# A change to a kernel

A Trainium2 kernel in raw Bass. Each change is traced through the code before it is run; then its result is given, and at the end why.

## The inputs

From the reference program:

~~~python
kernel_name = 'mk_conv_preact_d1_conv_nhwc256_90a124'
_drawn_inputs = setup_inputs
def setup_inputs(seed: int = 0):
    np.random.seed(seed)
    _w = jnp.asarray
    def _rec_inputs():
        import jax
        import jax.numpy as jnp
        _gk = jax.random.key(seed)
        x = -0.0003929 + 0.9999 * jax.random.normal(jax.random.fold_in(_gk, 1), (16, 64, 64, 256), jnp.float32)
        return x
    x = _rec_inputs()
    def _L0_conv_setup():
        import jax, jax.numpy as jnp
        import numpy as np
        B, H, W, C = (16, 64, 64, 256)
        key = jax.random.key(seed)
        k1, k2, k3 = jax.random.split(key, 3)
        x = jax.random.normal(k1, (B, H, W, C), dtype=jnp.float32)
        W_qkv = jax.random.normal(k2, (C, 3 * C), dtype=jnp.float32) / np.sqrt(C)
        W_out = jax.random.normal(k3, (C, C), dtype=jnp.float32) / np.sqrt(C)
        b_out = jnp.zeros((C,), dtype=jnp.float32)
        return {'x': x, 'W_qkv': W_qkv, 'W_out': W_out, 'b_out': b_out}
    _L0_conv_all = _L0_conv_setup()
    _L0_conv_in = {k: v for k, v in _L0_conv_all.items() if k in ('W_qkv', 'W_out', 'b_out', )}
    del _L0_conv_all
    return {
        "x": x,
        "L0_conv_W_qkv": _L0_conv_in["W_qkv"],
        "L0_conv_W_out": _L0_conv_in["W_out"],
        "L0_conv_b_out": _L0_conv_in["b_out"],
    }
def setup_inputs(seed=0):
    import zlib
    import numpy as np
    out = dict(_drawn_inputs(seed))
    spreads = {'L0_conv_b_out': (0.0, 0.1)}
    factors = {}
    for name, (base, spread) in spreads.items():
        noise = np.random.default_rng([zlib.crc32(name.encode()), seed]).standard_normal(out[name].shape)
        drawn = base * np.exp(spread * noise) if base else spread * noise
        out[name] = jnp.asarray(drawn.astype(out[name].dtype))
    for name, factor in factors.items():
        out[name] = (out[name] * factor).astype(out[name].dtype)
    return out
~~~

## The kernel

This version passes the check below. Parts that the changes do not touch are left out, as marked.

~~~python
from contextlib import ExitStack
import concourse.bass as bass
from concourse import mybir
ALU = mybir.AluOpType
ACT = mybir.ActivationFunctionType
AX_X = mybir.AxisListType.X
F32 = mybir.dt.float32
F32R = mybir.dt.float32r
P = 128
GROUPS = 32
EPS = 1e-5
TILES = 4
CH = TILES * P
NCH = 8
HALF = NCH // 2
DOUBLED = (0, 1, 2)
EMIT_ORDER = (3, 4, 5, 6, 7, 0, 1, 2)
X_SLOTS = 4
E_SLOTS = 3
S_SLOTS = 4
O_SLOTS = 2
XS_AFTER = {0: (4, 8), 2: (8, 12), 3: (12, 16)}
FIRST_XT = (8, 11, 15)
POOL_LOW = 3
def build(nc: bass.Bass, xt: bass.AP, xn: bass.AP, w: bass.AP, b_out: bass.AP, out: bass.AP):
    B, _, _, CB, _ = xt.shape
    C = CB * P
    GC = C // GROUPS
# ... lines 29 to 33 left out
    with ExitStack() as ctx:
        def sb(name, shape, dt=F32):
            return ctx.enter_context(nc.sbuf_tensor(name, shape, dt))
        def psum(name, shape):
            return ctx.enter_context(nc.psum_tensor(name, shape, F32))
        def sem(name):
            return ctx.enter_context(nc.semaphore(name))
        XT = NCH + len(DOUBLED)
        xt_hi = sb("xt_hi", [P, XT, CB, CH], F32R)
        with nc.sbuf_tensor("xt_raw", [P, XT, CB, CH], F32) as xt_raw:
            pass
        xt_lo = sb("xt_lo", [P, XT, CB, CH], F32R)
        with nc.sbuf_tensor("e_raw", [P, NCH, TILES, C], F32) as e_raw:
            pass
        e_lo = sb("e_lo", [P, NCH, TILES, C], F32R)
        e_hi = sb("e_hi", [P, E_SLOTS, TILES, C], F32R)
        x_hi = sb("x_hi", [P, X_SLOTS, TILES, C + 2], F32R)
        with nc.sbuf_tensor("x_raw", [P, X_SLOTS, TILES, C], F32) as x_raw:
            pass
        x_lo = sb("x_lo", [P, X_SLOTS, TILES, C], F32R)
        xs = sb("xs", [P, S_SLOTS, CH])
        with nc.sbuf_tensor("w_setup", [P, 2, CB, C], F32) as w_setup:
            pass
        o_stage = sb("o_stage", [P, O_SLOTS, CB, CH])
        wv_t, wo = w_setup[:, 0], w_setup[:, 1]
        wk = sb("wk", [P, CB, C])
        wk_hi = sb("wk_hi", [P, CB, C], F32R)
        with nc.sbuf_tensor("u_last", [P, CB, C], F32) as u_last:
            pass
        wk_lo = sb("wk_lo", [P, CB, C], F32R)
        with nc.sbuf_tensor("wq_t", [P, CB, C], F32) as wq_t:
            pass
        wq_lo = sb("wq_lo", [P, CB, C], F32R)
        wq_hi = sb("wq_hi", [P, CB, C], F32R)
        wvo_hi = sb("wvo_hi", [P, CB, C], F32R)
        wvo_lo = sb("wvo_lo", [P, CB, C], F32R)
        wq_sum = sb("wq_sum", [P, C])
        b_col = sb("b_col", [P, CB])
        neg_half = sb("neg_half", [P, CB])
        one_col = sb("one_col", [P, 1])
        zero_eye = sb("zero_eye", [P, 3 * P])
        ident = zero_eye[:, P:2 * P]
        eye = [zero_eye[:, P:3 * P], zero_eye[:, 0:2 * P]]
        grp = sb("grp", [P, P])
        mx = sb("mx", [P, C])
        with nc.sbuf_tensor("acc", [P, CB, C], F32) as acc:
            pass
        acc_lo = sb("acc_lo", [P, CB, C], F32R)
        m_full = acc
        acc_hi = sb("acc_hi", [P, CB, C], F32R)
        m_hi = acc_hi
        with nc.sbuf_tensor("u_sb", [P, CB, C], F32) as u_sb:
            pass
        u_lo = sb("u_lo", [P, CB, C], F32R)
        u_hi = sb("u_hi", [P, CB, C], F32R)
        m_lo = u_lo
        bn = sb("bn", [P, CB, NCH, 6])
        mv = sb("mv", [P, CB, 2])
        dev = sb("dev", [P, CB])
        var2 = sb("var2", [P, CB])
        var_eps = sb("var_eps", [P, CB])
        neg_mean = sb("neg_mean", [P, 2, CB])
        rstd = sb("rstd", [P, 2, CB])
        m_blk = sb("m_blk", [P, 2, CB])
        m_blk_hi = sb("m_blk_hi", [P, 2, CB], F32R)
        m_blk_lo = sb("m_blk_lo", [P, 2, CB], F32R)
        ident_r = sb("ident_r", [P, P], F32R)
        nm_parts = sb("nm_parts", [P, CB, 2], F32R)
        bias_hi = sb("bias_hi", [P, CB])
        wait_holder = sb("wait_holder", [P, 1])
        m_all = sb("m_all", [P, CB])
        dm = sb("dm", [P, 2, CB])
        alpha = sb("alpha", [P, 2, CB])
        z0 = sb("z0", [P, CB])
        z = sb("z", [P, CB])
        rz = sb("rz", [P, CB])
        b_mean = sb("b_mean", [P, CB])
        bias = sb("bias", [P, CB])
        ps_k = psum("ps_k", [P, 2, 2, 2 * C])
        ps_g0 = psum("ps_g0", [P, CB, CH])
        ps_e = psum("ps_e", [P, CB, CH])
        ps_g = (ps_g0, ps_e)
# ... lines 116 to 119 left out
        b_loaded = sem("b_loaded")
        xt_loaded = [sem(f"xt_loaded{j}") for j in range(NCH)]
        x_loaded = [sem(f"x_loaded{s}") for s in range(X_SLOTS)]
        xs_loaded = [sem(f"xs_loaded{s}") for s in range(S_SLOTS)]
        stored = [sem(f"stored{s}") for s in range(O_SLOTS)]
        last_stored = sem("last_stored")
        filled = sem("filled")
        consts_ready = sem("consts_ready")
        setup_ps = sem("setup_ps")
        setup_sb = sem("setup_sb")
        bn_done = sem("bn_done")
        mv_ready = sem("mv_ready")
        mean_ps = sem("mean_ps")
        mean_read = sem("mean_read")
        var2_ready = sem("var2_ready")
        var_ps = sem("var_ps")
        var_eps_ready = sem("var_eps_ready")
        rstd_ready = sem("rstd_ready")
        wk_hi_ready = sem("wk_hi_ready")
        wk_ready = sem("wk_ready")
        xt_hi_ready = sem("xt_hi_ready")
        xt_lo_ready = sem("xt_lo_ready")
        x_hi_ready = sem("x_hi_ready")
        x_lo_ready = sem("x_lo_ready")
        k_ps = sem("k_ps")
        k_out = sem("k_out")
        max_done = sem("max_done")
        t_ps = sem("t_ps")
        m_blk_ready = sem("m_blk_ready")
        m_blk_hi_ready = sem("m_blk_hi_ready")
        m_blk_lo_ready = sem("m_blk_lo_ready")
        ident_r_ready = sem("ident_r_ready")
        nm_hi_ready = sem("nm_hi_ready")
        nm_parts_ready = sem("nm_parts_ready")
# ... lines 154 to 186 left out
        def slot(j, parity):
            return NCH + DOUBLED.index(j) if parity and j in DOUBLED else j
        def images(engine, period):
            for b in range(B):
                period(b, b % 2, b < B - 1, b < B - 2)
        def e_lo_count(b, j):
            return b * NCH + j + 1 - POOL_LOW
        def stats_psum(b, which):
            return ps_k[:, 0, 0, C + which * CB:C + (which + 1) * CB] if b == 1 else ps_k[:, 1, which, 0:CB]
        def max_psum(b, blk):
            return ps_e if b == 0 and blk == 0 else (ps_g0, ps_k[:, 0])[blk]
        def combined(b):
            return (u_sb, m_hi, m_lo) if b < B - 1 else (u_last, wk_hi, wk_lo)
        def late(b, u, h):
            return b == B - 2 and CB * u + h >= CB * NCH - 3
        LATE = ((NCH - 2, 1), (NCH - 1, 0), (NCH - 1, 1))
        block = ctx.enter_context(nc.Block())
        @block.sync
        def _(sp):
            def row(ap, n):
                return ap[bass.ds(n, 1)].rearrange("a p n -> (a p) n")
            def load_xt(b, parity, j):
                sp.dma_start(xt_raw[:, slot(j, parity)].rearrange("p c n -> p (c n)"),
                             row(xt_chunks, b * NCH + j)).then_inc(xt_loaded[j], 16)
            def load_x(b, j):
                sp.dma_start(x_raw[:, j % X_SLOTS].rearrange("p t c -> p (t c)"),
                             row(xn_chunks, b * NCH + j)).then_inc(x_loaded[j % X_SLOTS], 16)
            def load_xs(b, q):
                src = xt_halves[bass.ds(b * NCH + q // CB, 1)][:, :, q % CB, :].rearrange("a p n -> (a p) n")
                sp.dma_start(xs[:, q % S_SLOTS, :], src).then_inc(xs_loaded[q % S_SLOTS], 16)
            def store_last():
                for h in range(CB):
                    sp.wait_ge(o_ready, B * (CB * NCH) - CB + h + 1)
                    sp.dma_start(out_chunks[bass.ds((B - 1) * NCH + EMIT_ORDER[NCH - 1], 1), :, h, :].rearrange("a p n -> (a p) n"),
                                 o_stage[:, (NCH - 1) % O_SLOTS, h, :]).then_inc(last_stored, 16)
            def store(b, u):
                sp.wait_ge(o_ready, b * (CB * NCH) + CB * u + CB)
                sp.dma_start(out_chunks[bass.ds(b * NCH + EMIT_ORDER[u], 1)].rearrange("a p h n -> (a p) h n"),
                             o_stage[:, u % O_SLOTS]).then_inc(stored[u % O_SLOTS], 16)
# ... lines 226 to 269 left out
                    if more2 and u in XS_AFTER:
                        for q in range(*XS_AFTER[u]):
                            sp.wait_ge(bn_done, b * (NCH * CB) + 2 * NCH * CB + q - S_SLOTS + 1)
                            load_xs(b + 2, q)
            images(sp, period)
            for k in range(O_SLOTS):
                sp.wait_ge(stored[k], 16 * (B * NCH // O_SLOTS - (k == (NCH - 1) % O_SLOTS)))
            sp.wait_ge(last_stored, 16 * CB)
        @block.gpsimd
        def _(pool):
            nc.gpsimd.memset(one_col[:], 1.0).then_inc(consts_ready, 1)
            nc.gpsimd.memset(neg_half[:], -0.5).then_inc(consts_ready, 1)
            nc.gpsimd.memset(x_hi[:].bitcast(F32)[:, :, :, C:C + 2], 1.0).then_inc(consts_ready, 1)
            nc.gpsimd.memset(zero_eye[:], 0.0).then_inc(filled, 1)
            pool.wait_ge(filled, 1)
            nc.gpsimd.affine_select(out=ident, in_=ident, compare_op=ALU.not_equal, fill=1.0, base=0,
                                    pattern=[[-1, P]], channel_multiplier=1).then_inc(consts_ready, 1)
            nc.gpsimd.memset(grp[:], 1.0 / GC).then_inc(filled, 1)
            pool.wait_ge(filled, 2)
            g3 = grp[:].rearrange("p (g i) -> p g i", i=GC)
            nc.gpsimd.affine_select(out=g3, in_=g3, compare_op=ALU.is_ge, fill=0.0, base=0,
                                    pattern=[[-GC, P // GC], [0, GC]], channel_multiplier=1).then_inc(filled, 1)
            pool.wait_ge(filled, 3)
            nc.gpsimd.affine_select(out=g3, in_=g3, compare_op=ALU.is_ge, fill=0.0, base=GC - 1,
                                    pattern=[[GC, P // GC], [0, GC]], channel_multiplier=-1).then_inc(consts_ready, 1)
            def xt_low(b, parity, j, first=False):
                pool.wait_ge(xt_hi_ready, b * NCH + (j + 1))
                if first:
                    pool.wait_ge(bn_done, CB * (j + 1))
                s = slot(j, parity)
                nc.gpsimd.tensor_tensor(xt_lo[:, s], xt_raw[:, s], xt_hi[:, s].bitcast(F32),
                                        ALU.subtract).then_inc(xt_lo_ready, 1)
            def x_low(b, j):
                pool.wait_ge(x_hi_ready, b * NCH + (j + 1))
                s = j % X_SLOTS
                nc.gpsimd.tensor_tensor(x_lo[:, s], x_raw[:, s], x_hi[:, s, :, 0:C].bitcast(F32),
                                        ALU.subtract).then_inc(x_lo_ready, 1)
            def first_e_low(j):
                pool.wait_ge(e_ready, j + 1)
                nc.gpsimd.tensor_tensor(e_lo[:, j], e_raw[:, j], e_hi[:, j % E_SLOTS].bitcast(F32),
                                        ALU.subtract).then_inc(e_lo_first, 1)
            def rstd_of(b, parity):
                pool.wait_ge(var_eps_ready, b + 1)
                nc.gpsimd.tensor_tensor(rstd[:, parity], var_eps[:], neg_half[:], ALU.pow).then_inc(rstd_ready, 1)
            for j in range(5):
                xt_low(0, 0, j, first=True)
            rstd_of(0, 0)
            pool.wait_ge(wk_ready, 1)
            for j in range(5, NCH):
                xt_low(0, 0, j, first=True)
            for j in range(X_SLOTS):
                x_low(0, j)
            pool.wait_ge(setup_sb, 3)
            nc.gpsimd.tensor_tensor(wq_lo[:], wq_t[:], wq_hi[:].bitcast(F32), ALU.subtract).then_inc(wq_lo_ready, 1)
            for j in range(POOL_LOW):
                first_e_low(j)
# ... lines 326 to 345 left out
            images(pool, period)
        @block.tensor
        def _(pe):
            def k_mm(parity, j, t, ws, xs_, c, start, stop):
                return nc.tensor.matmul(ps_k[:, j % 2, t // 2, (t % 2) * C:(t % 2 + 1) * C],
                                        (xt_hi, xt_lo)[xs_][:, slot(j, parity), c, t * P:(t + 1) * P],
                                        (wk_hi, wk_lo)[ws][:, c, :],
                                        start=start, stop=stop, skip_group_check=True)
            def keys_high(b, parity, j, t0, t1):
                if t0 == 0:
                    pe.wait_ge(xt_hi_ready, b * NCH + (j + 1))
                    if j == 0:
                        pe.wait_ge(wk_ready, b + 1)
                    if j >= 2:
                        pe.wait_ge(max_done, b * (TILES * NCH) + TILES * (j - 1))
                for t in range(t0, t1):
                    for ws in (0, 1):
                        for c in range(CB):
                            k_mm(parity, j, t, ws, 0, c, t % 2 == 0 and ws == 0 and c == 0, False)
            def first_keys_high():
                pe.wait_ge(xt_hi_ready, 1)
                for ws in (0, 1):
                    for t in range(TILES):
                        for c in range(CB):
                            if t == 0:
                                pe.wait_ge((wk_hi_ready, wk_ready)[ws], 1)
                            k_mm(0, 0, t, ws, 0, c, t % 2 == 0 and ws == 0 and c == 0, False)
            def keys_low(b, parity, j, t0, t1):
                pe.wait_ge(xt_lo_ready, b * NCH + (j + 1))
                for t in range(t0, t1):
                    for c in range(CB):
                        last = k_mm(parity, j, t, 0, 1, c, False, c == CB - 1)
                    if t % 2 == 1:
                        last.then_inc(k_ps, 1)
            def keys(b, parity, j):
                keys_high(b, parity, j, 0, TILES)
                keys_low(b, parity, j, 0, TILES)
            def keys_tiles(b, parity, j, t0, t1):
                for t in range(t0, t1):
                    keys_high(b, parity, j, t, t + 1)
                    keys_low(b, parity, j, t, t + 1)
            def turn_max(b, blk):
                to = max_psum(b, blk)
                pe.wait_ge(max_done, b * (TILES * NCH) + TILES * HALF * (blk + 1))
                for d in range(CB):
                    last = nc.tensor.transpose(to[:, 0, d * P:(d + 1) * P], mx[:, d * P:(d + 1) * P], ident)
                last.then_inc(t_ps, 1)
            def spread_max(b, blk):
                to = max_psum(b, blk)
                if b == 0 and blk == 0:
                    pe.wait_ge(ident_r_ready, 1)
                for part, ready in ((m_blk_hi, m_blk_hi_ready), (m_blk_lo, m_blk_lo_ready)):
                    pe.wait_ge(ready, b * 2 + (blk + 1))
                    for d in range(CB):
                        last = nc.tensor.matmul(to[:, 1, d * P:(d + 1) * P],
                                                part[:, blk, d:d + 1].broadcast_to([P, P]), ident_r[:],
                                                start=(part is m_blk_hi and d == 0), stop=(part is m_blk_lo),
                                                skip_group_check=True)
                last.then_inc(bc_ps, 1)
            def stats_mean(b):
                pe.wait_ge(mv_ready, b + 1)
                nc.tensor.matmul(stats_psum(b, 0), grp[:], mv[:, :, 0], start=True, stop=True).then_inc(mean_ps, 1)
            def stats_var(b):
                pe.wait_ge(var2_ready, b + 1)
                nc.tensor.matmul(stats_psum(b, 1), grp[:], var2[:], start=True, stop=True).then_inc(var_ps, 1)
            def gather_high(b, j):
                pe.wait_ge(e_hi_ready, b * NCH + (j + 1))
                if b == 0 and j == 0:
                    pe.wait_ge(wvo_lo_ready, 1)
                elif j == (HALF if b == 0 else 0):
                    pe.wait_ge(sub_done, b * NCH + HALF)
                if j == HALF and not (isinstance(b, int) and b == 0):
                    pe.wait_ge(o_ready, b * (CB * NCH) - (len(LATE) if b == B - 1 else 0))
                pe.wait_ge(x_lo_ready, b * NCH + (j + 1))
                for t in range(TILES):
                    for d in range(CB):
                        w_ = e_hi[:, j % E_SLOTS, t, d * P:(d + 1) * P]
                        nc.tensor.matmul(ps_g[j // HALF][:, d, 0:C + 2], w_, x_hi[:, j % X_SLOTS, t, :],
                                         start=(j % HALF == 0 and t == 0), stop=False, skip_group_check=True)
                        nc.tensor.matmul(ps_g[j // HALF][:, d, 0:C], w_, x_lo[:, j % X_SLOTS, t, :],
                                         start=False, stop=False, skip_group_check=True)
            def gather_low(b, j):
                if b == 0 and j < POOL_LOW:
                    pe.wait_ge(e_lo_first, j + 1)
                else:
                    pe.wait_ge(e_lo_ready, e_lo_count(b, j))
                for t in range(TILES):
                    for d in range(CB):
                        last = nc.tensor.matmul(ps_g[j // HALF][:, d, 0:C + 2], e_lo[:, j, t, d * P:(d + 1) * P],
                                                x_hi[:, j % X_SLOTS, t, :], start=False,
                                                stop=(j % HALF == HALF - 1 and t == TILES - 1),
                                                skip_group_check=True)
                last.then_inc(g_ps, 1)
            def gather(b, j):
                gather_high(b, j)
                gather_low(b, j)
            def combine_u(b):
                _, hi, _ = combined(b)
                for c in range(CB):
                    for d in range(CB):
# ... lines 446 to 449 left out
                        for w_ in (wq_hi, wq_lo):
                            nc.tensor.matmul(ps_g0[:, c, 0:C], hi[:, d, c * P:(c + 1) * P], w_[:, d, :],
                                             start=(d == 0 and w_ is wq_hi), stop=False, skip_group_check=True)
                for c in range(CB):
                    for d in range(CB):
                        if c == 0:
                            pe.wait_ge(acc_lo_ready, b * CB + (d + 1))
                        last = nc.tensor.matmul(ps_g0[:, c, 0:C], acc_lo[:, d, c * P:(c + 1) * P], wq_hi[:, d, :],
                                                start=False, stop=(d == CB - 1), skip_group_check=True)
                    last.then_inc(u_ps, 1)
            def combine_m(b):
                _, _, lo = combined(b)
                for i in range(CB):
                    for c in range(CB):
                        if i == 0:
                            pe.wait_ge(u_hi_ready, b * CB + (c + 1))
                        for w_ in (wvo_hi, wvo_lo):
                            nc.tensor.matmul(ps_g0[:, i, 0:C], u_hi[:, c, i * P:(i + 1) * P], w_[:, c, :],
                                             start=(c == 0 and w_ is wvo_hi), stop=False, skip_group_check=True)
                for i in range(CB):
                    for c in range(CB):
                        if i == 0:
                            pe.wait_ge(u_lo_ready, b * CB + (c + 1))
                        last = nc.tensor.matmul(ps_g0[:, i, 0:C], lo[:, c, i * P:(i + 1) * P], wvo_hi[:, c, :],
                                                start=False, stop=(c == CB - 1), skip_group_check=True)
                    last.then_inc(m_ps, 1)
            def bias_sum(b):
                pe.wait_ge(nm_parts_ready, b + 1)
                _, hi, lo = combined(b)
                for h in range(CB):
                    for part in (hi, lo):
                        for c in range(CB):
                            last = nc.tensor.matmul(ps_g0[:, 0, 2 * h:2 * h + 2], part[:, c, h * P:(h + 1) * P],
                                                    nm_parts[:, c, :], start=(h == 0 and part is hi and c == 0),
                                                    stop=(part is lo and c == CB - 1), skip_group_check=True)
                last.then_inc(bias_ps, 1)
            def out_psum(b, u, h):
                if late(b, u, h):
                    return (ps_k[:, 1, 0, :], ps_k[:, 1, 1, :], ps_k[:, 0, 0, :])[LATE.index((u, h))]
                return ps_e[:, h, :]
            def emit_high(b, parity, u, h):
                if late(b, u, h):
                    pe.wait_ge(max_done, B * (TILES * NCH))
                    pe.wait_ge(sub_done, B * NCH)
                elif u > 0:
                    pe.wait_ge(o_ready, b * (CB * NCH) + (CB * (u - 1) + h + 1))
                elif h == 0:
                    pe.wait_ge(m_hi_ready, b + 1)
                _, hi, _ = combined(b)
                s = slot(EMIT_ORDER[u], parity)
                for n, x_ in enumerate((xt_hi, xt_lo)):
                    for c in range(CB):
                        nc.tensor.matmul(out_psum(b, u, h), hi[:, c, h * P:(h + 1) * P], x_[:, s, c, :],
                                         start=(n == 0 and c == 0), stop=False, skip_group_check=True)
            def emit_low(b, parity, u, h):
                if u == 0 and h == 0:
                    pe.wait_ge(m_lo_ready, b + 1)
                _, _, lo = combined(b)
                s = slot(EMIT_ORDER[u], parity)
                for c in range(CB):
                    last = nc.tensor.matmul(out_psum(b, u, h), lo[:, c, h * P:(h + 1) * P], xt_hi[:, s, c, :],
                                            start=False, stop=(c == CB - 1), skip_group_check=True)
                last.then_inc(e_ps, 1)
            def emit(b, parity, u):
                for h in range(CB):
                    if not late(b, u, h):
                        emit_high(b, parity, u, h)
                        emit_low(b, parity, u, h)
            def emit_late(b, parity, i):
                emit_high(b, parity, *LATE[i])
                emit_low(b, parity, *LATE[i])
            pe.wait_ge(consts_ready, 5)
            stats_mean(0)
            stats_var(0)
            pe.wait_ge(wvo_loaded, 32)
            def values_out(c):
                for e in range(CB):
                    last = nc.tensor.matmul(ps_g0[:, c, 0:C], wv_t[:, e, c * P:(c + 1) * P], wo[:, e, :],
                                            start=(e == 0), stop=(e == CB - 1))
                last.then_inc(setup_ps, 1)
            values_out(0)
            first_keys_high()
            keys_low(0, 0, 0, 0, TILES)
            for j in range(1, HALF):
                keys(0, 0, j)
            values_out(1)
            pe.wait_ge(wq_loaded, 16)
            for d in range(CB):
                last = nc.tensor.matmul(ps_e[:, 1, 0:C], one_col[:].broadcast_to([P, P]), wq_t[:, d, :],
                                        start=(d == 0), stop=(d == CB - 1))
            last.then_inc(setup_ps, 1)
            keys(0, 0, 4)
            turn_max(0, 0)
            keys(0, 0, 5)
            pe.wait_ge(setup_sb, 2)
            spread_max(0, 0)
            for j in range(6, NCH):
                keys(0, 0, j)
            def period(b, parity, more, more2):
                n, np_ = b + 1, 1 - parity
                gather_high(b, 0)
                turn_max(b, 1)
                if more and b:
                    stats_mean(n)
                gather_low(b, 0)
                gather_high(b, 1)
                spread_max(b, 1)
                if more and b:
# ... lines 558 to 598 left out
        def _(act):
            def xt_high(b, parity, j):
                act.wait_ge(xt_loaded[j], b * 16 + 16)
                s = slot(j, parity)
                nc.scalar.activation(xt_hi[:, s], xt_raw[:, s], ACT.Copy).then_inc(xt_hi_ready, 1)
            def x_high(b, j):
                act.wait_ge(x_loaded[j % X_SLOTS], b * 32 + 16 * (j // X_SLOTS) + 16)
                s = j % X_SLOTS
                nc.scalar.activation(x_hi[:, s, :, 0:C], x_raw[:, s], ACT.Copy).then_inc(x_hi_ready, 1)
            def keys_out(b, j, h):
                act.wait_ge(k_ps, b * (2 * NCH) + (2 * j + h + 1))
                nc.scalar.activation(e_raw[:, j, 2 * h:2 * h + 2, :].rearrange("p t c -> p (t c)"),
                                     ps_k[:, j % 2, h, :], ACT.Copy).then_inc(k_out, 1)
            def exps(b, j):
                act.wait_ge(sub_done, b * NCH + (j + 1))
                if j >= E_SLOTS:
                    act.wait_ge(g_ps, b * NCH + (j - E_SLOTS + 1))
                nc.scalar.activation(e_hi[:, j % E_SLOTS], e_raw[:, j], ACT.Exp).then_inc(e_hi_ready, 1)
                if j > HALF:
                    act.wait_ge(e_lo_ready, e_lo_count(b, j - 1))
                if j == HALF and 0 < b < B - 1:
                    act.wait_ge(var_eps_ready, b + 2)
                to = ps_exp if j >= HALF else e_raw[:, j].rearrange("p t c -> p (t c)")
                nc.scalar.activation(to, e_raw[:, j].rearrange("p t c -> p (t c)"), ACT.Exp).then_inc(e_ready, 1)
            def scales(b):
                act.wait_ge(dm_ready, b + 1)
                nc.scalar.activation(alpha[:], dm[:], ACT.Exp).then_inc(alpha_ready, 1)
            def wk_high(b, parity):
                act.wait_ge(rstd_ready, b + 1)
                for c in range(CB):
                    last = nc.scalar.activation(wk_hi[:, c, :], wk[:, c, :], ACT.Copy, scale=rstd[:, parity, c:c + 1])
                last.then_inc(wk_hi_ready, 1)
            def acc_high(b):
                act.wait_ge(rz_ready, b + 1)
                for d in range(CB):
                    act.wait_ge(acc_ready, b * CB + (d + 1))
                    nc.scalar.activation(combined(b)[1][:, d, :], acc[:, d, :], ACT.Copy,
                                         scale=rz[:, d:d + 1]).then_inc(acc_hi_ready, 1)
            def u_high(b, parity):
                for c in range(CB):
                    act.wait_ge(u_ready, b * CB + (c + 1))
                    nc.scalar.activation(u_hi[:, c, :], combined(b)[0][:, c, :], ACT.Copy,
                                         scale=rstd[:, parity, c:c + 1]).then_inc(u_hi_ready, 1)
            def emit_half(b, u, h):
                act.wait_ge(e_ps, b * (CB * NCH) + (CB * u + h + 1))
                if u == 0 and h == 0:
                    act.wait_ge(bias_ready, b + 1)
                if h == 0 and (b or u >= O_SLOTS):
                    act.wait_ge(stored[u % O_SLOTS], b * (16 * NCH // O_SLOTS) + 16 * (u // O_SLOTS))
                src = ps_e[:, h, :]
                if late(b, u, h):
                    src = (ps_k[:, 1, 0, :], ps_k[:, 1, 1, :], ps_k[:, 0, 0, :])[LATE.index((u, h))]
                nc.scalar.activation(o_stage[:, u % O_SLOTS, h, :], src, ACT.Identity,
                                     bias=bias[:, h:h + 1]).then_inc(o_ready, 1)
            def emit(b, u):
                for h in range(CB):
                    if not late(b, u, h):
                        emit_half(b, u, h)
            for j in range(NCH):
                xt_high(0, 0, j)
            act.wait_ge(wk_loaded, 16)
            wk_high(0, 0)
            act.wait_ge(consts_ready, 5)
            nc.scalar.activation(ident_r[:], ident, ACT.Copy).then_inc(ident_r_ready, 1)
            for j in range(X_SLOTS):
                x_high(0, j)
                keys_out(0, j, 0)
                keys_out(0, j, 1)
            act.wait_ge(setup_ps, 2)
            nc.scalar.activation(wvo_hi[:], ps_g0[:, :, 0:C], ACT.Copy).then_inc(setup_sb, 1)
            act.wait_ge(setup_ps, 3)
            nc.scalar.activation(wq_sum[:], ps_e[:, 1, 0:C], ACT.Copy).then_inc(setup_sb, 1)
            nc.scalar.activation(wq_hi[:], wq_t[:], ACT.Copy).then_inc(setup_sb, 1)
            for j in range(4, NCH):
                keys_out(0, j, 0)
                keys_out(0, j, 1)
                if j == 5:
                    exps(0, 0)
            exps(0, 1)
            exps(0, 2)
            def period(b, parity, more, more2):
# ... lines 680 to 695 left out
                def both_out(j):
                    if more:
                        keys_out(n, j, 0)
                        keys_out(n, j, 1)
# ... lines 700 to 745 left out
                emit(b, 7)
            images(act, period)
        @block.vector
        def _(dve):
            def bn_first(j):
                dve.wait_ge(xt_loaded[j], 16)
                for c in range(CB):
                    nc.vector.bn_stats(bn[:, c, j, :], xt_raw[:, j, c, :]).then_inc(bn_done, 1)
            def bn_half(b, q):
                dve.wait_ge(xs_loaded[q % S_SLOTS], b * (16 * NCH * CB // S_SLOTS) - 16 * NCH * CB // S_SLOTS
                            + 16 * (q // S_SLOTS) + 16)
                if q == 0:
                    dve.wait_ge(mv_ready, b)
                nc.vector.bn_stats(bn[:, q % CB, q // CB, :], xs[:, q % S_SLOTS, :]).then_inc(bn_done, 1)
            def bn_sum(b):
                dve.wait_ge(bn_done, b * (NCH * CB) + NCH * CB)
                nc.vector.memset(wait_holder[:], 0.0)
                for c in range(CB):
                    last = nc.vector.bn_aggr(mv[:, c, :], bn[:, c, :, :].rearrange("p k s -> p (k s)"))
                last.then_inc(mv_ready, 1)
            def mean_of(b, parity):
                dve.wait_ge(mean_ps, b + 1)
                nc.vector.tensor_tensor(dev[:], mv[:, :, 0], stats_psum(b, 0), ALU.subtract)
                nc.vector.tensor_scalar(neg_mean[:, parity, :], stats_psum(b, 0), -1.0, None,
                                        ALU.mult).then_inc(mean_read, 1)
                dve.wait_ge(mean_read, b + 1)
                for c in range(CB):
                    last = nc.vector.tensor_scalar(var2[:, c:c + 1], dev[:, c:c + 1], dev[:, c:c + 1], mv[:, c, 1:2],
                                                   ALU.mult, ALU.add)
                last.then_inc(var2_ready, 1)
            def var_of(b):
                dve.wait_ge(var_ps, b + 1)
                nc.vector.tensor_scalar(var_eps[:], stats_psum(b, 1), EPS, None, ALU.add).then_inc(var_eps_ready, 1)
            def wk_low(b, parity):
                dve.wait_ge(wk_hi_ready, b + 1)
                for c in range(CB):
                    last = nc.vector.scalar_tensor_tensor(out=wk_lo[:, c, :], in0=wk[:, c, :],
                                                          scalar=rstd[:, parity, c:c + 1],
                                                          in1=wk_hi[:, c, :].bitcast(F32),
                                                          op0=ALU.mult, op1=ALU.subtract)
                last.then_inc(wk_ready, 1)
            def key_max(b, j, h):
                dve.wait_ge(k_out, b * (2 * NCH) + (2 * j + h + 1))
                for t in (2 * h, 2 * h + 1):
                    tile = ps_k[:, j % 2, h, (t % 2) * C:(t % 2 + 1) * C]
                    if j % HALF == 0 and t == 0:
                        if j or b:
                            dve.wait_ge(t_ps, b * 2 + j // HALF)
                        nc.vector.tensor_copy(mx[:], tile).then_inc(max_done, 1)
                    else:
                        dve.wait_ge(max_done, b * (TILES * NCH) + (TILES * j + t))
                        nc.vector.tensor_tensor(mx[:], tile, mx[:], ALU.max).then_inc(max_done, 1)
            def key_maxes(b, j):
                key_max(b, j, 0)
                key_max(b, j, 1)
            def block_max(b, blk):
                src = max_psum(b, blk)
                dve.wait_ge(t_ps, b * 2 + (blk + 1))
                nc.vector.tensor_reduce(m_blk[:, blk, :], src[:, 0, 0:C].rearrange("p (d n) -> p d n", d=CB),
                                        AX_X, ALU.max).then_inc(m_blk_ready, 1)
                dve.wait_ge(m_blk_ready, b * 2 + (blk + 1))
                nc.vector.tensor_copy(m_blk_hi[:, blk, :], m_blk[:, blk, :]).then_inc(m_blk_hi_ready, 1)
                dve.wait_ge(m_blk_hi_ready, b * 2 + (blk + 1))
                nc.vector.tensor_tensor(m_blk_lo[:, blk, :], m_blk[:, blk, :], m_blk_hi[:, blk, :].bitcast(F32),
                                        ALU.subtract).then_inc(m_blk_lo_ready, 1)
            def block_scales(b):
                dve.wait_ge(m_blk_ready, b * 2 + 2)
                nc.vector.tensor_reduce(m_all[:], m_blk[:].rearrange("p k d -> p d k"), AX_X,
                                        ALU.max).then_inc(m_all_ready, 1)
                dve.wait_ge(m_all_ready, b + 1)
                nc.vector.tensor_tensor(dm[:], m_blk[:], m_all[:].unsqueeze(1).broadcast_to([P, 2, CB]),
                                        ALU.subtract).then_inc(dm_ready, 1)
            def shift(b, j):
                blk = j // HALF
                src = max_psum(b, blk)
                if j % HALF == 0:
                    dve.wait_ge(bc_ps, b * 2 + (blk + 1))
                nc.vector.tensor_tensor(e_raw[:, j], e_raw[:, j],
                                        src[:, 1, 0:C].unsqueeze(1).broadcast_to([P, TILES, C]),
                                        ALU.subtract).then_inc(sub_done, 1)
            def e_low(b, j):
                dve.wait_ge(e_ready, b * NCH + (j + 1))
                exact = ps_exp if j >= HALF else e_raw[:, j].rearrange("p t c -> p (t c)")
                nc.vector.tensor_tensor(e_lo[:, j].rearrange("p t c -> p (t c)"), exact,
                                        e_hi[:, j % E_SLOTS].bitcast(F32).rearrange("p t c -> p (t c)"),
                                        ALU.subtract).then_inc(e_lo_ready, 1)
            def take_first(b):
                dve.wait_ge(g_ps, b * NCH + HALF)
                dve.wait_ge(alpha_ready, b + 1)
                nc.vector.tensor_tensor(z0[:], ps_g0[:, :, C], alpha[:, 0, :], ALU.mult).then_inc(z0_ready, 1)
                for d in range(CB):
                    last = nc.vector.tensor_scalar(acc[:, d, :], ps_g0[:, d, 0:C], alpha[:, 0, d:d + 1], None, ALU.mult)
                last.then_inc(acc0_ready, 1)
# ... lines 839 to 852 left out
            def acc_low(b):
                for d in range(CB):
                    dve.wait_ge(acc_hi_ready, b * CB + (d + 1))
                    nc.vector.scalar_tensor_tensor(out=acc_lo[:, d, :], in0=acc[:, d, :], scalar=rz[:, d:d + 1],
                                                   in1=combined(b)[1][:, d, :].bitcast(F32), op0=ALU.mult,
                                                   op1=ALU.subtract).then_inc(acc_lo_ready, 1)
            def mean_bias(b, parity):
                if b == 0:
                    dve.wait_ge(b_loaded, 16)
                nc.vector.tensor_tensor(b_mean[:], b_col[:], neg_mean[:, parity, :],
                                        ALU.subtract).then_inc(b_mean_ready, 1)
                nc.vector.tensor_copy(nm_parts[:, :, 0], neg_mean[:, parity, :]).then_inc(nm_hi_ready, 1)
                dve.wait_ge(nm_hi_ready, b + 1)
                nc.vector.tensor_tensor(nm_parts[:, :, 1], neg_mean[:, parity, :], nm_parts[:, :, 0].bitcast(F32),
                                        ALU.subtract).then_inc(nm_parts_ready, 1)
            def take_u(b, parity):
                for c in range(CB):
                    dve.wait_ge(u_ps, b * CB + (c + 1))
                    nc.vector.scalar_tensor_tensor(out=combined(b)[0][:, c, :], in0=wq_sum[:],
                                                   scalar=neg_mean[:, parity, c:c + 1], in1=ps_g0[:, c, 0:C],
                                                   op0=ALU.mult, op1=ALU.add).then_inc(u_ready, 1)
            def u_low(b, parity):
                for c in range(CB):
                    dve.wait_ge(u_hi_ready, b * CB + (c + 1))
                    nc.vector.scalar_tensor_tensor(out=combined(b)[2][:, c, :], in0=combined(b)[0][:, c, :],
                                                   scalar=rstd[:, parity, c:c + 1],
                                                   in1=u_hi[:, c, :].bitcast(F32), op0=ALU.mult,
                                                   op1=ALU.subtract).then_inc(u_lo_ready, 1)
            def take_m(b, parity):
                for i in range(CB):
                    dve.wait_ge(m_ps, b * CB + (i + 1))
                    last = nc.vector.scalar_tensor_tensor(out=combined(b)[1][:, i, :], in0=ps_g0[:, i, 0:C],
                                                          scalar=rstd[:, parity, i:i + 1], in1=eye[i],
                                                          op0=ALU.mult, op1=ALU.add)
                last.then_inc(m_hi_ready, 1)
                for i in range(CB):
                    last = nc.vector.scalar_tensor_tensor(out=m_full[:, i, :], in0=ps_g0[:, i, 0:C],
                                                          scalar=rstd[:, parity, i:i + 1], in1=eye[i],
                                                          op0=ALU.mult, op1=ALU.add)
                last.then_inc(m_full_ready, 1)
                dve.wait_ge(m_hi_ready, b + 1)
                dve.wait_ge(m_full_ready, b + 1)
                nc.vector.tensor_tensor(combined(b)[2][:], m_full[:], combined(b)[1][:].bitcast(F32),
                                        ALU.subtract).then_inc(m_lo_ready, 1)
            def bias_of(b):
                dve.wait_ge(bias_ps, b + 1)
                dve.wait_ge(b_mean_ready, b + 1)
                if not (isinstance(b, int) and b == 0):
                    dve.wait_ge(o_ready, b * (CB * NCH))
                sums = ps_g0[:, 0, 0:2 * CB].rearrange("p (h k) -> p h k", k=2)
                nc.vector.tensor_tensor(bias_hi[:], sums[:, :, 0], b_mean[:], ALU.add).then_inc(bias_hi_ready, 1)
                dve.wait_ge(bias_hi_ready, b + 1)
                nc.vector.tensor_tensor(bias[:], sums[:, :, 1], bias_hi[:], ALU.add).then_inc(bias_ready, 1)
# ... lines 906 to 920 left out
            nc.vector.tensor_tensor(wvo_lo[:], ps_g0[:, :, 0:C], wvo_hi[:].bitcast(F32),
                                    ALU.subtract).then_inc(wvo_lo_ready, 1)
            bn_half(1, 10)
            key_maxes(0, 4)
# ... lines 925 to 974 left out
                def bn_halves(q0, q1):
                    if more2:
                        for q in range(q0, q1):
                            bn_half(b + 2, q)
# ... lines 979 to 1019 left out
def kernel(**inputs):
# ... lines 1021 to 1024 left out
    B, H, W, C = x.shape
    CB = C // P
# ... lines 1027 to 1034 left out
    for name, a in (("xt", xt), ("xn", xn), ("w", w), ("b_out", b_out)):
        arrays[f"in_{name}_dram"] = a
        args.append(nc.dram_tensor(f"in_{name}_dram", a.shape, mybir.dt.from_np(a.dtype), kind="ExternalInput").ap())
    o = nc.dram_tensor("out_0_dram", (B, NCH, CB, P, CH), F32, kind="ExternalOutput").ap()
# ... lines 1039 to 1043 left out
~~~

## The check

Each version is built for the chip and then run in the instruction-level simulator with its race detector on. The run must end, and the outputs must be finite and agree with the reference within bounds. A version can fail by a data race, a semaphore race, a deadlock, NaN or inf, wrong values, a read of memory that it has not written, or a refusal by the build. The simulator fills memory that was never written with NaN and refuses most reads of bytes that still belong to an earlier tile.

## Change 1, to the kernel above

~~~diff
--- before.py
+++ after.py
@@ -71,10 +71,15 @@
         b_col = sb("b_col", [P, CB])
         neg_half = sb("neg_half", [P, CB])
         one_col = sb("one_col", [P, 1])
-        zero_eye = sb("zero_eye", [P, 3 * P])
-        ident = zero_eye[:, P:2 * P]
-        eye = [zero_eye[:, P:3 * P], zero_eye[:, 0:2 * P]]
-        grp = sb("grp", [P, P])
+        with nc.sbuf_tensor("zero_eye", [P, 3 * P], F32) as zero_eye:
+            pass
+        zero_eye_r = sb("zero_eye_r", [P, 3 * P], F32R)
+        ident_r = zero_eye_r[:, P:2 * P]
+        ident = zero_eye_r[:, P:2 * P].bitcast(F32)
+        eye = [zero_eye_r[:, P:3 * P].bitcast(F32), zero_eye_r[:, 0:2 * P].bitcast(F32)]
+        with nc.sbuf_tensor("grp", [P, P], F32) as grp:
+            pass
+        grp_r = sb("grp_r", [P, P], F32R)
         mx = sb("mx", [P, C])
         with nc.sbuf_tensor("acc", [P, CB, C], F32) as acc:
             pass
@@ -97,7 +102,8 @@
         m_blk = sb("m_blk", [P, 2, CB])
         m_blk_hi = sb("m_blk_hi", [P, 2, CB], F32R)
         m_blk_lo = sb("m_blk_lo", [P, 2, CB], F32R)
-        ident_r = sb("ident_r", [P, P], F32R)
+        var_hi = sb("var_hi", [P, CB], F32R)
+        var_lo = sb("var_lo", [P, CB], F32R)
         nm_parts = sb("nm_parts", [P, CB, 2], F32R)
         bias_hi = sb("bias_hi", [P, CB])
         wait_holder = sb("wait_holder", [P, 1])
@@ -132,6 +138,9 @@
         mean_ps = sem("mean_ps")
         mean_read = sem("mean_read")
         var2_ready = sem("var2_ready")
+        grp_r_ready = sem("grp_r_ready")
+        var_hi_ready = sem("var_hi_ready")
+        var_lo_ready = sem("var_lo_ready")
         var_ps = sem("var_ps")
         var_eps_ready = sem("var_eps_ready")
         rstd_ready = sem("rstd_ready")
@@ -282,7 +291,7 @@
             nc.gpsimd.memset(x_hi[:].bitcast(F32)[:, :, :, C:C + 2], 1.0).then_inc(consts_ready, 1)
             nc.gpsimd.memset(zero_eye[:], 0.0).then_inc(filled, 1)
             pool.wait_ge(filled, 1)
-            nc.gpsimd.affine_select(out=ident, in_=ident, compare_op=ALU.not_equal, fill=1.0, base=0,
+            nc.gpsimd.affine_select(out=zero_eye[:, P:2 * P], in_=zero_eye[:, P:2 * P], compare_op=ALU.not_equal, fill=1.0, base=0,
                                     pattern=[[-1, P]], channel_multiplier=1).then_inc(consts_ready, 1)
             nc.gpsimd.memset(grp[:], 1.0 / GC).then_inc(filled, 1)
             pool.wait_ge(filled, 2)
@@ -392,22 +401,28 @@
                 last.then_inc(t_ps, 1)
             def spread_max(b, blk):
                 to = max_psum(b, blk)
-                if b == 0 and blk == 0:
-                    pe.wait_ge(ident_r_ready, 1)
                 for part, ready in ((m_blk_hi, m_blk_hi_ready), (m_blk_lo, m_blk_lo_ready)):
                     pe.wait_ge(ready, b * 2 + (blk + 1))
                     for d in range(CB):
                         last = nc.tensor.matmul(to[:, 1, d * P:(d + 1) * P],
-                                                part[:, blk, d:d + 1].broadcast_to([P, P]), ident_r[:],
+                                                part[:, blk, d:d + 1].broadcast_to([P, P]), ident_r,
                                                 start=(part is m_blk_hi and d == 0), stop=(part is m_blk_lo),
                                                 skip_group_check=True)
                 last.then_inc(bc_ps, 1)
             def stats_mean(b):
                 pe.wait_ge(mv_ready, b + 1)
-                nc.tensor.matmul(stats_psum(b, 0), grp[:], mv[:, :, 0], start=True, stop=True).then_inc(mean_ps, 1)
+                nc.tensor.matmul(stats_psum(b, 0), grp_r[:].bitcast(F32), mv[:, :, 0], start=True, stop=True).then_inc(mean_ps, 1)
             def stats_var(b):
-                pe.wait_ge(var2_ready, b + 1)
-                nc.tensor.matmul(stats_psum(b, 1), grp[:], var2[:], start=True, stop=True).then_inc(var_ps, 1)
+                if b == 0:
+                    pe.wait_ge(var2_ready, 1)
+                    nc.tensor.matmul(stats_psum(0, 1), grp_r[:].bitcast(F32), var2[:], start=True,
+                                     stop=True).then_inc(var_ps, 1)
+                    return
+                for part, ready in ((var_hi, var_hi_ready), (var_lo, var_lo_ready)):
+                    pe.wait_ge(ready, b)
+                    last = nc.tensor.matmul(stats_psum(b, 1), grp_r[:], part[:], start=(part is var_hi),
+                                            stop=(part is var_lo))
+                last.then_inc(var_ps, 1)
             def gather_high(b, j):
                 pe.wait_ge(e_hi_ready, b * NCH + (j + 1))
                 if b == 0 and j == 0:
@@ -519,6 +534,7 @@
                 emit_high(b, parity, *LATE[i])
                 emit_low(b, parity, *LATE[i])
             pe.wait_ge(consts_ready, 5)
+            pe.wait_ge(grp_r_ready, 1)
             stats_mean(0)
             stats_var(0)
             pe.wait_ge(wvo_loaded, 32)
@@ -539,6 +555,7 @@
                                         start=(d == 0), stop=(d == CB - 1))
             last.then_inc(setup_ps, 1)
             keys(0, 0, 4)
+            pe.wait_ge(ident_r_ready, 1)
             turn_max(0, 0)
             keys(0, 0, 5)
             pe.wait_ge(setup_sb, 2)
@@ -654,12 +671,13 @@
                 for h in range(CB):
                     if not late(b, u, h):
                         emit_half(b, u, h)
+            act.wait_ge(consts_ready, 5)
+            nc.scalar.activation(zero_eye_r[:], zero_eye[:], ACT.Copy).then_inc(ident_r_ready, 1)
+            nc.scalar.activation(grp_r[:], grp[:], ACT.Copy).then_inc(grp_r_ready, 1)
             for j in range(NCH):
                 xt_high(0, 0, j)
             act.wait_ge(wk_loaded, 16)
             wk_high(0, 0)
-            act.wait_ge(consts_ready, 5)
-            nc.scalar.activation(ident_r[:], ident, ACT.Copy).then_inc(ident_r_ready, 1)
             for j in range(X_SLOTS):
                 x_high(0, j)
                 keys_out(0, j, 0)
@@ -773,6 +791,13 @@
                     last = nc.vector.tensor_scalar(var2[:, c:c + 1], dev[:, c:c + 1], dev[:, c:c + 1], mv[:, c, 1:2],
                                                    ALU.mult, ALU.add)
                 last.then_inc(var2_ready, 1)
+                if b == 0:
+                    return
+                dve.wait_ge(var2_ready, b + 1)
+                nc.vector.tensor_copy(var_hi[:], var2[:]).then_inc(var_hi_ready, 1)
+                dve.wait_ge(var_hi_ready, b)
+                nc.vector.tensor_tensor(var_lo[:], var2[:], var_hi[:].bitcast(F32),
+                                        ALU.subtract).then_inc(var_lo_ready, 1)
             def var_of(b):
                 dve.wait_ge(var_ps, b + 1)
                 nc.vector.tensor_scalar(var_eps[:], stats_psum(b, 1), EPS, None, ALU.add).then_inc(var_eps_ready, 1)
@@ -879,6 +904,8 @@
                                                    in1=u_hi[:, c, :].bitcast(F32), op0=ALU.mult,
                                                    op1=ALU.subtract).then_inc(u_lo_ready, 1)
             def take_m(b, parity):
+                if b == 0:
+                    dve.wait_ge(ident_r_ready, 1)
                 for i in range(CB):
                     dve.wait_ge(m_ps, b * CB + (i + 1))
                     last = nc.vector.scalar_tensor_tensor(out=combined(b)[1][:, i, :], in0=ps_g0[:, i, 0:C],
~~~

### Trace

1. The diff, hunk by hunk.
- H1: `zero_eye` and `grp` become released F32 handles, each followed by an F32R tensor (`zero_eye_r` [128, 384], `grp_r` [128, 128]). `ident_r`, `ident` and `eye` become views of `zero_eye_r`.
- H2: the separate `ident_r` tensor goes; `var_hi`, `var_lo` [128, 2] F32R come in.
- H3: semaphores `grp_r_ready`, `var_hi_ready`, `var_lo_ready`.
- H4: the identity `affine_select` names `zero_eye[:, P:2 * P]`.
- H5: `spread_max` loses its `ident_r_ready` wait; `stats_mean` uses `grp_r` as F32; `stats_var` for b ≥ 1 becomes two F32R matmuls into `stats_psum(b, 1)`.
- H6: PE waits on `grp_r_ready` 1 before `stats_mean(0)`.
- H7: PE waits on `ident_r_ready` 1 before `turn_max(0, 0)`.
- H8: ACT opens with `consts_ready` 5 and copies `zero_eye` to `zero_eye_r` and `grp` to `grp_r`; the old `ident_r` copy goes.
- H9: `mean_of` splits `var2` into `var_hi`, `var_lo` for b ≥ 1.
- H10: `take_m(0)` waits on `ident_r_ready` 1.

2. H1, H4, aliasing. The `with ...: pass` form frees the F32 handle's bytes before the next `sb` call, as with `xt_raw` and `xt_lo`. The F32R tensor of the same size (1536 and 512 bytes a partition) is then expected on the same bytes. Who writes `zero_eye_r` and `grp_r` under those names? Only the two ACT copies of H8, over the whole tensor `[:]`. Is any reader left on the F32 names afterwards? `ident`, `eye` and both stats matmuls now go through the `_r` names. The F32 names are touched only by the four Pool setup writes and the ACT copies, so every later read follows a full write under its own name.

3. H8, the in-place copies. `consts_ready` gets five increments: `one_col`, `neg_half`, the `x_hi` memset, the identity select and the second `grp` select. `act.wait_ge(consts_ready, 5)` needs all five. The `zero_eye` memset is before the identity select through `filled` 1, and the `grp` chain runs through `filled` 2 and 3. All Pool writes are thus complete before ACT reads. Source and destination cover the same elements at the same offsets, with no shifted overlap. The values are 0, 1 and 1/GC = 1/8 (GC = 256/32), all exact in a shortened mantissa.

4. H8, deadlock? ACT now blocks on Pool's five constants before `xt_high(0, 0, 0)`. Pool issues those before its first `xt_low` wait on `xt_hi_ready`, and they wait only on `filled`. PE's new `grp_r_ready` wait depends on ACT's second instruction alone. No cycle forms. The neighbour after the copies is `xt_high`, which writes `xt_hi`, a disjoint tensor. The moved `consts_ready` wait comes earlier, so `x_high`, beside the Pool-written ones columns of `x_hi`, is still behind it.

5. H5, H7, readers of the identity. `turn_max` reads `ident` (now ACT-written). The first call is `turn_max(0, 0)`, directly after `pe.wait_ge(ident_r_ready, 1)`. `spread_max(0, 0)` comes later in the PE stream, so the removed wait is replaced by the earlier one. `ident_r_ready` has one increment, so the value 1 is unambiguous. The transpose takes `mx` F32 and `ident` as F32: same dtypes as before. `ident_r` is already an AP slice, hence the dropped `[:]`.

6. H10. `take_m` reads `eye[0]` = columns 128:384 and `eye[1]` = columns 0:256 of `zero_eye_r`, each 256 wide. The new wait at b = 0 puts DVE behind the ACT write; later images inherit it. Other users of `ident` or `eye` in the left-out lines (`period`, `take_second`) cannot be checked.

7. H9, semaphore counts. `mean_of(b)` raises `var2_ready` to b + 1. For b = 1: wait `var2_ready` 2, copy, `var_hi_ready` = 1, wait 1, subtract, `var_lo_ready` = 1. For b = 8 the values are 9, 8, 8; for b = 15 they are 16, 15, 15. PE waits `ready, b` = 1, 8, 15, which match. Both same-engine reads after writes (`var2` to the copy, `var_hi` to the subtract) carry a semaphore, as the Trainium skill's "VectorE: DVE Perf Modes" requires for a DVE read of the previous DVE write.

8. H9, overwrite of `var_hi`/`var_lo` while PE still reads? `mean_of(b + 1)` starts with `wait_ge(mean_ps, b + 2)`, raised by `stats_mean(b + 1)`, which PE issues after `stats_var(b)`. The Trainium skill's "TensorE: Matmul & The Clock Gate" states that matmuls start and end in program order, so the completion increment covers the earlier reads. Against DVE's own subtract of image b, PE's `var_lo_ready` wait carries the order through the same chain. `var2` is rewritten behind `mean_read` b + 2, later still.

9. H5, PSUM collision with `mean_of`? For b ≥ 2, `stats_psum(b, 0)` is `ps_k[:, 1, 0]` and `stats_psum(b, 1)` is `ps_k[:, 1, 1]`: different 2 KiB banks (2C = 512 fp32). For b = 1 both are in bank `ps_k[:, 0, 0]`, columns 256:258 and 258:260. DVE reads the mean before `mean_read`; `var_hi_ready` is raised after `mean_read`, `var2_ready` and the copy. The first new matmul starts later than the old one did, so the mean reads are closed.

10. H5, accumulation. The group is `start=True` on `var_hi`, then `start=False, stop=True` on `var_lo`, both on the same 2 columns and all 128 partitions. The Trainium skill's "PSUM — Partial Sum Buffer" says the first matmul clears the written-bits of the whole bank and sets those of its own columns; the second then adds. Only a PE wait stands between the two, so no other `start` intervenes. The old single matmul also had `start=True` at this place in the PE stream, so the clearing at b = 1 hits the same bank at the same point. `var_ps` is raised once an image, on `last`, so `var_of` still waits b + 1 correctly. `skip_group_check` is absent; the group opens and closes in two consecutive matmuls on one region.

11. H5, operands and values. `grp_r` F32R [128, 128] is stationary, written by an ACT copy into F32R. `var_hi` and `var_lo` are F32R [128, 2], contiguous, written by DVE as `m_blk_hi` and `m_blk_lo` are. The moving width is 2, as for `nm_parts[:, c, :]`; the PSUM offsets are column 258 (byte 1032) or 0, both 8-byte aligned. The result is grpᵀ(hi + lo) with hi + lo ≈ `var2` to near fp32 accuracy and exact weights 1/8. `stats_mean` and `stats_var(0)` stay F32 by F32.

12. New PE waits in the period. `stats_var(n)` now waits for two more DVE instructions inside the same `mean_of(n)` call, which depend on DVE alone. No new cross-engine cycle arises. SBUF shrinks by 512 bytes and grows by two tiny tensors; three semaphores are added to a total near 95, under the 256 on the core, of which some are reserved.

13. Weighing. No fault is certain on the printed lines. The riskiest new access is the in-place ACT copy `zero_eye` to `zero_eye_r` and its readers; it is closed by `act.wait_ge(consts_ready, 5)` before it and by the `ident_r_ready` waits before `turn_max(0, 0)` and in `take_m(0)`. The residual risk is a builder check on the F32R group or the bitcast operands. The forecast is a pass.

Verdict before the run: it passes the check (chance of passing: 80 in 100).

### Result

The version passed the check. It also gave the right result on a Trainium2 chip.

## Why change 1 passed

A near version read memory that it had not written, or went out of bounds:

~~~text
RuntimeError: Attempt to read data for sbuf tensor zero_eye (id: 31) accessed memory that's potentially conflicting with
  - zero_eye_r (line 36, 
~~~

From that version to this one:

~~~diff
--- before.py
+++ after.py
@@ -76,6 +76,6 @@
         zero_eye_r = sb("zero_eye_r", [P, 3 * P], F32R)
         ident_r = zero_eye_r[:, P:2 * P]
-        ident = zero_eye[:, P:2 * P]
-        eye = [zero_eye[:, P:3 * P], zero_eye[:, 0:2 * P]]
+        ident = zero_eye_r[:, P:2 * P].bitcast(F32)
+        eye = [zero_eye_r[:, P:3 * P].bitcast(F32), zero_eye_r[:, 0:2 * P].bitcast(F32)]
         with nc.sbuf_tensor("grp", [P, P], F32) as grp:
             pass
@@ -292,5 +292,5 @@
             nc.gpsimd.memset(zero_eye[:], 0.0).then_inc(filled, 1)
             pool.wait_ge(filled, 1)
-            nc.gpsimd.affine_select(out=ident, in_=ident, compare_op=ALU.not_equal, fill=1.0, base=0,
+            nc.gpsimd.affine_select(out=zero_eye[:, P:2 * P], in_=zero_eye[:, P:2 * P], compare_op=ALU.not_equal, fill=1.0, base=0,
                                     pattern=[[-1, P]], channel_multiplier=1).then_inc(consts_ready, 1)
             nc.gpsimd.memset(grp[:], 1.0 / GC).then_inc(filled, 1)
@@ -673,5 +673,5 @@
                         emit_half(b, u, h)
             act.wait_ge(consts_ready, 5)
-            nc.scalar.activation(ident_r, ident, ACT.Copy).then_inc(ident_r_ready, 1)
+            nc.scalar.activation(zero_eye_r[:], zero_eye[:], ACT.Copy).then_inc(ident_r_ready, 1)
             nc.scalar.activation(grp_r[:], grp[:], ACT.Copy).then_inc(grp_r_ready, 1)
             for j in range(NCH):
~~~

The weak point is the aliasing. `with nc.sbuf_tensor("zero_eye", ...) as zero_eye: pass` releases the handle, and `zero_eye_r` takes the same bytes; the message confirms this by naming both tensors. The deciding rule comes from the message and the check: once bytes are written as `zero_eye_r`, a read of them as `zero_eye` is refused.

The near version copied `ident` into `ident_r`, columns 128:256 of `zero_eye_r`, yet kept `ident = zero_eye[:, P:2 * P]` and `eye` on the old name. The message names no instruction. The refused read is likely the transpose in `turn_max(0, 0)`, the first printed reader after the copy; `take_m` reads `eye` later. The same views were safe in the original kernel, where `zero_eye` came from `sb` and `ident_r` had its own bytes.

Here `ident = zero_eye_r[:, P:2 * P].bitcast(F32)` and the matching `eye` move every printed later read to the new name. `activation(zero_eye_r[:], zero_eye[:], ACT.Copy)` writes all 384 columns, which `eye` needs because its two views span 0:384. That copy is the last printed read of `zero_eye`, behind `consts_ready` 5, and `ident_r_ready` orders the readers after it.

The values are 0 and 1, so the near version's bytes would likely have been right on a chip (no chip run of that version is shown).

The trace in hindsight. The forecast was right. Step 2 decided it: it checked that every later read uses the `_r` names after a full write, which is what the near version broke. Steps 3, 5 and 6 closed the ordering.

One false count, in step 2: "four Pool setup writes". There are five: two memsets and three `affine_select` calls.

Step 12's "near 95" semaphores was a guess over left-out lines, and too high: the whole kernel had 84, 87 with the new three; 48 are printed, 51 with the new three. Steps 6 and 8 rested on left-out parts of `period`. Step 2's "expected on the same bytes" is confirmed for `zero_eye` by the message. The pass settles step 13's doubt: the build accepted the F32R group and the bitcast operands.

To carry over. When a released F32 handle and a new F32R tensor share bytes and an in-place copy renames them, check that every later view points at the new name. Check too that the copy covers every column those views read, behind a semaphore.
